# A change to a kernel

A Trainium2 kernel in raw Bass. Each change is traced through the code before it is run; then its result is given, and at the end why.

## The inputs

From the reference program:

~~~python
kernel_name = 'mk_adaln_d1_jaxref_r4_ea3c21'
~~~

The reference program's inputs, by name, type and shape:

~~~text
L0_attn_x: float32 [2, 2048, 256]
L0_attn_norm_w: float32 [256]
L0_attn_W_in: float32 [1024, 256]
L0_attn_conv_w: float32 [512, 1, 4]
L0_attn_conv_b: float32 [512]
L0_attn_W_x: float32 [192, 512]
L0_attn_W_dt: float32 [512, 64]
L0_attn_b_dt: float32 [512]
L0_attn_A_log: float32 [512, 64]
L0_attn_Dp: float32 [512]
L0_attn_W_out: float32 [256, 512]
L0_ffn_ln1_w: float32 [256]
L0_ffn_ln1_b: float32 [256]
L0_ffn_ln2_w: float32 [256]
L0_ffn_ln2_b: float32 [256]
L0_ffn_smha_sim: float32 [256, 8]
L0_ffn_smha_gates: float32 [8]
L0_ffn_q_proj: float32 [8, 256, 128]
L0_ffn_k_proj: float32 [8, 256, 128]
L0_ffn_v_proj: float32 [8, 256, 128]
L0_ffn_o_proj: float32 [8, 128, 256]
L0_ffn_moe_sim: float32 [256, 8]
L0_ffn_moe_gates: float32 [8]
L0_ffn_w1: float32 [8, 256, 256]
L0_ffn_w2: float32 [8, 256, 256]
L0_c: float32 [2, 256]
L0_wmod: float32 [256, 1536]
~~~

## The kernel

This version passes the check below. Parts that the changes do not touch are left out, as marked.

~~~python
from contextlib import ExitStack
import numpy as np
import concourse.bass as bass
from concourse import mybir
P = 128
F32 = mybir.dt.float32
BF16 = mybir.dt.bfloat16
ALU = mybir.AluOpType
ACT = mybir.ActivationFunctionType
AX = mybir.AxisListType
ds = bass.ds
BANK = 512
EPS_LN = 1e-5
# ... lines 14 to 24 left out
def adaln_mamba_moe(nc, t, out, dbg=None):
    B, T, C = t["x"].shape
    KC = C // P
    DI = t["WinT"].shape[1] // 2
# ... lines 29 to 32 left out
    NT = T // P
    NTA = B * NT
# ... lines 35 to 42 left out
    GR = 4
    TPB = BANK // C
    NB = TPC // TPB
    with ExitStack() as whole:
        in_use = []
        def sem(name):
            in_use.append(nc.alloc_semaphore(name=name))
            return in_use[-1]
# ... lines 51 to 54 left out
        def sb(ctx, name, shape, dt=F32):
            return ctx.enter_context(nc.sbuf_tensor(name, shape, dt))
        def psum(ctx, name, shape, dt=F32):
            return ctx.enter_context(nc.psum_tensor(name, shape, dt))
        x_loaded = [sem(f"x_loaded{b}") for b in range(B)]
        u_dram = nc.dram_tensor("u_dram", [B, P, ND, T], F32).ap()
        c_dram = nc.dram_tensor("c_dram", [B, NS, T], F32).ap()
        resid = sb(whole, "resid", [P, NTA * C])
        mod = sb(whole, "mod", [P, B, 6, C])
# ... lines 64 to 68 left out
        chan = sb(whole, "chan", [P, ND, TAPS + 3])
        root = sb(whole, "root", [P, len(LOG1P)])
        st = sb(whole, "st", [P, NTA * 6])
        mean = sb(whole, "mean", [P, NTA])
        rstd = sb(whole, "rstd", [P, NTA])
# ... lines 74 to 79 stand in the diff
            c_bc = sb(ph, "c_bc", [P, B * KC, P])
            wmod = sb(ph, "wmod", [P, KC, 6 * C])
            gates = sb(ph, "gates", [P, 2, NE])
# ... lines 83 to 105 stand in the diff
                sp.dma_start(a_exp[:], t["A_log"].rearrange("(m p) n -> p m n", p=P)).then_inc(u_small, 16)
                sp.dma_start(norm_w[:], t["norm_w"].partition_broadcast(P)).then_inc(u_bc, 16)
                sp.dma_start(chan[:, :, 0:TAPS], t["conv_w"].rearrange("(m p) k -> p m k", p=P)).then_inc(u_bc, 16)
                for v, name in enumerate(("conv_b", "b_dt", "Dp")):
# ... lines 110 to 119 stand in the diff
                nc.gpsimd.memset(ident[:], 0.0).then_inc(u_ident, 1)
                for i, (_, shift, _) in enumerate(LOG1P):
                    nc.gpsimd.memset(root[:, i:i + 1], shift).then_inc(u_root, 1)
                pool.wait_ge(u_ident, 1)
                nc.gpsimd.affine_select(out=ident[:], in_=ident[:], compare_op=ALU.not_equal, fill=1.0, base=0,
# ... lines 125 to 149 stand in the diff
                        last = nc.tensor.matmul(ps_sim[:, s * NE:(s + 1) * NE], ones[:], sims2[:, s, k, :],
                                                start=(k == 0), stop=(k == KC - 1))
                last.then_inc(u_sim, 1)
            @block.vector
            def _(dve):
                nc.vector.memset(ones[:], 1.0).then_inc(u_dve, 1)
# ... lines 156 to 199 stand in the diff
                return ap.unsqueeze(2).to_broadcast([P, n, NE])
            then(nc.vector.tensor_scalar_max(red[:, 0, :], red[:, 0, :], 1e-12))
            then(nc.vector.reciprocal(rnorm[:, lo:lo + n], red[:, 0, :]))
            then(nc.vector.tensor_tensor(lg[:], psl.rearrange("p (t e) -> p t e", e=NE),
                                         per_token(rnorm[:, lo:lo + n]), ALU.mult))
            then(nc.vector.tensor_tensor(lg[:], lg[:], sig[:, which, :].unsqueeze(1).to_broadcast([P, n, NE]),
                                         ALU.subtract))
            for k in range(2):
                cur = l2 if k else lg
                then(nc.vector.tensor_reduce(red[:, 1 + k, :], cur[:], AX.X, ALU.max))
                then(nc.vector.tensor_tensor(one[:], cur[:], per_token(red[:, 1 + k, :]), ALU.is_ge))
                then(nc.vector.tensor_tensor(key[:], one[:], rank[:].unsqueeze(1).to_broadcast([P, n, NE]), ALU.mult))
                then(nc.vector.tensor_reduce(red[:, 3, :], key[:], AX.X, ALU.max))
                then(nc.vector.tensor_tensor(one[:] if k else mask[:], key[:], per_token(red[:, 3, :]), ALU.is_equal))
                if k == 0:
                    then(nc.vector.scalar_tensor_tensor(out=l2[:], in0=mask[:], scalar=-1e4, in1=lg[:],
                                                        op0=ALU.mult, op1=ALU.add))
            then(nc.vector.tensor_tensor(mask[:], mask[:], one[:], ALU.add))
            then(nc.vector.tensor_scalar(red[:, 4, :], red[:, 1, :], 0.0, None, ALU.is_le))
            then(nc.vector.tensor_tensor(mask[:], mask[:], per_token(red[:, 4, :]), ALU.mult))
# ... lines 220 to 223 left out
            return nc.vector.tensor_tensor(l2[:], lg[:], per_token(red[:, 5, :]), ALU.subtract)
        def gate_weights(then, which, lo, n, gb):
            l2, mask, red = gb["l2"], gb["mask"], gb["red"]
            out_w = rw[:, which, lo * NE:(lo + n) * NE].rearrange("p (t e) -> p t e", e=NE)
            then(nc.vector.tensor_tensor(l2[:], l2[:], mask[:], ALU.mult))
            then(nc.vector.tensor_reduce(red[:, 3, :], l2[:], AX.X, ALU.add))
            then(nc.vector.reciprocal(red[:, 4, :], red[:, 3, :]))
            then(nc.vector.tensor_tensor(out_w, l2[:], red[:, 4, :].unsqueeze(2).to_broadcast([P, n, NE]), ALU.mult))
        for b in range(B):
            lo = b * NT
            with ExitStack() as seq:
# ... lines 235 to 237 left out
                duT = sb(seq, f"duT{b}", [P, NT, DI])
                bT = sb(seq, f"bT{b}", [P, NT, NS])
                early = seq.enter_context(ExitStack())
                win = sb(early, f"win{b}", [P, KC, DI])
                wx = sb(early, f"wx{b}", [P, ND, DTR + 2 * NS])
                wdt = sb(early, f"wdt{b}", [DTR, DI])
                with ExitStack() as ph:
                    u = sb(ph, f"u{b}", [P, ND, T])
                    dtb = sb(ph, f"dtb{b}", [DTR + NS, T])
# ... lines 247 to 259 stand in the diff
                    nb = [ex[p // TPC][:, p % TPC * C:(p % TPC + 1) * C] for p in range(NBR)]
                    c_out = [duT[0:NS, NT - 2 + p, :] for p in range(2)]
                    ps_t = psum(ph, f"ps_t{b}", [P, 2, BANK])
                    ps_i = psum(ph, f"ps_i{b}", [P, 2, BANK])
                    ps_x = psum(ph, f"ps_x{b}", [P, 2, BANK])
# ... lines 265 to 273 stand in the diff
                    s_cs = [sem(f"c{b}_cs{c}") for c in range(CH)]
                    def chunk(c):
                        return slice(c * BANK, (c + 1) * BANK)
                    def unit(v):
                        c, mp = divmod(v, 2)
                        x = ring[v % DEEP]
                        pair = slice(2 * mp, 2 * mp + 2)
                        return c, 2 * mp, x, xd[:, pair, chunk(c)], u[:, pair, chunk(c)]
                    def two(buf):
                        return buf.rearrange("p (c n) -> p c n", c=2)
                    block = ph.enter_context(nc.Block())
                    @block.sync
                    def _(sp):
                        sp.dma_start(win[:], t["WinT"][:, 0:DI].rearrange("(k p) n -> p k n", p=P)).then_inc(s_w, 16)
                        sp.dma_start(wx[:], t["WxT"].rearrange("(k p) n -> p k n", p=P)).then_inc(s_w, 16)
                        sp.dma_start(wdt[:], t["WdtT"]).then_inc(s_w, 16)
                        if b + 1 < B:
                            sp.wait_ge(x_loaded[b + 1], 16 * (NT // GR))
# ... lines 292 to 300 left out
                    def _(pe):
                        def turn_normed(c):
                            for p in range(TPC):
                                i = c * TPC + p
                                pe.wait_ge(s_nb, i + 1)
                                if i >= 2:
                                    pe.wait_ge(s_cp, i - 1)
# ... lines 308 to 310 left out
                                last.then_inc(s_tr, 1)
                        def in_products(c):
                            pe.wait_ge(s_cp, (c + 1) * TPC)
                            for m in range(ND):
                                at = c * ND + m
                                if at >= 2:
                                    pe.wait_ge(s_xm, at - 1)
# ... lines 318 to 353 left out
                        def turn_du(v):
                            c, m0, _, _, _ = unit(v)
                            pe.wait_ge(s_du, v + 1)
                            if v == 0:
                                pe.wait_ge(s_cp, NT)
                            else:
                                pe.wait_ge(s_tuc, v)
                            for j in range(TPC):
                                at = c * BANK + j * P
                                for mm in range(2):
                                    last = nc.tensor.transpose(ps_t[:, j // 2, (2 * (j % 2) + mm) * P:(2 * (j % 2) + mm + 1) * P],
                                                               u[:, m0 + mm, at:at + P], ident[:])
# ... lines 366 to 368 left out
                        pe.wait_ge(s_w, 16 * 3)
# ... lines 370 to 392 left out
                        turn_du(3)
                        delta_products(6)
                        turn_du(4)
                        delta_products(7)
                        for v in range(5, NV):
# ... lines 398 to 407 stand in the diff
                                act.wait_ge(s_h, i + 1)
                                if i:
                                    act.wait_ge(s_sqn, i)
                                nc.scalar.activation(junk[:], h[c % HR][:, p * C:(p + 1) * C], ACT.Square,
                                                     accum_out=ssq[:, lo + i:lo + i + 1]).then_inc(s_sqn, 1)
                        def rms_root(c):
                            cols = slice(lo + c * TPC, lo + (c + 1) * TPC)
                            act.wait_ge(s_ms, c + 1)
                            nc.scalar.activation(rnorm[:, cols], rnorm[:, cols], ACT.Sqrt).then_inc(s_rt, 1)
                        def keep_normed(c):
                            for p in range(TPC):
                                i = c * TPC + p
                                act.wait_ge(s_tr, i + 1)
                                nc.scalar.activation(xnT[:, :, i * P:(i + 1) * P],
                                                     ps_t[:, i % 2, 0:KC * P].rearrange("p (k n) -> p k n", k=KC),
                                                     ACT.Copy).then_inc(s_cp, 1)
                        def keep_in(c):
                            for m in range(ND):
                                at = c * ND + m
                                act.wait_ge(s_mm, at + 1)
                                nc.scalar.activation(xd[:, m, c * BANK + TAPS - 1:(c + 1) * BANK + TAPS - 1],
                                                     ps_i[:, at % 2, :], ACT.Copy).then_inc(s_xm, 1)
                        def silu(c):
                            for m in range(ND):
                                act.wait_ge(s_cv, (c * TAPS + TAPS - 1) * ND + m + 1)
                                nc.scalar.activation(u[:, m, chunk(c)], u[:, m, chunk(c)], ACT.Silu,
                                                     bias=chan[:, m, TAPS:TAPS + 1]).then_inc(s_u, 1)
                        def keep_x(c):
                            act.wait_ge(s_dt, c + 1)
                            nc.scalar.activation(dtb[:, chunk(c)], ps_d[:, 0, :], ACT.Copy).then_inc(s_dtc, 1)
# ... lines 438 to 440 left out
                            nc.scalar.activation(c_out[c % 2], ps_d[0:NS, 1, :], ACT.Copy).then_inc(s_cc, 1)
                        def keep_b(c):
                            act.wait_ge(s_bt, c + 1)
                            nc.scalar.activation(bT[:, c * TPC:(c + 1) * TPC, :],
                                                 ps_d[:, 0, :].rearrange("p (j d) -> p j d", d=P)[:, :, DTR:DTR + NS],
                                                 ACT.Copy).then_inc(s_btc, 1)
                        def keep_du(v):
# ... lines 448 to 452 left out
                            nc.scalar.activation(duT[:, c * TPC:(c + 1) * TPC, m0 * P:(m0 + 2) * P],
                                                 ps_t[:].rearrange("p c (j d) -> p (c j) d", d=2 * P),
                                                 ACT.Copy).then_inc(s_tuc, 1)
                        def soften(v):
# ... lines 457 to 461 left out
                            for j in range(2):
                                act.wait_ge(s_x, 2 * v + j + 1)
# ... lines 464 to 468 left out
                            for i in range(NQ):
# ... lines 470 to 472 left out
                                    act.wait_ge(s_sq, k - 2)
                                nc.scalar.activation(square[k % 3][:], e[:], ACT.Square, bias=root[:, i:i + 1],
                                                     scale=LOG1P[i][0]).then_inc(s_sq, 1)
                                if i == 1 and v >= 2:
                                    keep_du(v - 2)
# ... lines 478 to 485 stand in the diff
                        squares(2)
                        rms_root(1)
                        squares(3)
                        keep_normed(0)
# ... lines 490 to 511 left out
                        keep_du(NV - 1)
                    @block.vector
                    def _(dve):
                        step = [0]
                        def then(ins):
# ... lines 517 to 534 stand in the diff
                                dve.wait_ge(s_nb, (c - HR + 1) * TPC)
                            for p in range(TPC):
                                i = lo + c * TPC + p
                                nc.vector.scalar_tensor_tensor(out=h[c % HR][:, p * C:(p + 1) * C], in0=tile(resid, i),
                                                               scalar=mean[:, i:i + 1], in1=mod[:, b, CA, :],
                                                               op0=ALU.subtract, op1=ALU.mult).then_inc(s_cen, 1)
                            for p in range(TPC):
                                i = lo + c * TPC + p
                                dve.wait_ge(s_cen, c * TPC + p + 1)
                                nc.vector.scalar_tensor_tensor(out=h[c % HR][:, p * C:(p + 1) * C],
                                                               in0=h[c % HR][:, p * C:(p + 1) * C],
                                                               scalar=rstd[:, i:i + 1], in1=mod[:, b, SA, :],
                                                               op0=ALU.mult, op1=ALU.add).then_inc(s_h, 1)
                        def rms_mean(c):
                            cols = slice(lo + c * TPC, lo + (c + 1) * TPC)
                            dve.wait_ge(s_sqn, (c + 1) * TPC)
                            nc.vector.tensor_scalar(rnorm[:, cols], ssq[:, cols], 1.0 / C, EPS_RMS,
                                                    ALU.mult, ALU.add).then_inc(s_ms, 1)
                        def rms_scale(c):
                            cols = slice(lo + c * TPC, lo + (c + 1) * TPC)
                            dve.wait_ge(s_rt, c + 1)
                            then(nc.vector.reciprocal(rnorm[:, cols], rnorm[:, cols]))
                            for p in range(TPC):
                                i = c * TPC + p
                                if i >= NBR:
                                    dve.wait_ge(s_tr, i - NBR + 1)
                                nc.vector.scalar_tensor_tensor(out=nb[i % NBR], in0=h[c % HR][:, p * C:(p + 1) * C],
                                                               scalar=rnorm[:, lo + i:lo + i + 1], in1=norm_w[:],
                                                               op0=ALU.mult, op1=ALU.mult).then_inc(s_nb, 1)
                        def convolve(c):
                            for k in range(TAPS):
                                for m in range(ND):
                                    at = (c * TAPS + k) * ND + m
                                    src = xd[:, m, c * BANK + k:(c + 1) * BANK + k]
                                    if k == 0:
                                        dve.wait_ge(s_xm, c * ND + m + 1)
                                        nc.vector.tensor_scalar(u[:, m, chunk(c)], src, chan[:, m, 0:1], None,
                                                                ALU.mult).then_inc(s_cv, 1)
                                    else:
                                        dve.wait_ge(s_cv, at - ND + 1)
# ... lines 575 to 590 stand in the diff
                        modulate(3)
                        rms_scale(1)
                        rms_mean(2)
                        rms_mean(3)
                        rms_scale(2)
                        rms_scale(3)
                        dve.wait_ge(s_zero, 1)
                        def soften(v):
                            c, m0, x, delta, part = unit(v)
                            done = v * (NQ + 1)
                            for j in range(2):
                                dve.wait_ge(s_ab, 2 * v + j + 1)
                                nc.vector.tensor_scalar(xd[:, m0 + j, chunk(c)], x[:, j, :],
                                                        chan[:, m0 + j, TAPS + 1:TAPS + 2], 0.0,
                                                        ALU.add, ALU.max).then_inc(s_rl, 1)
                            dve.wait_ge(s_ex, v + 1)
                            for i in range(NQ):
# ... lines 608 to 610 left out
                                nc.vector.scalar_tensor_tensor(out=poly[:], in0=square[(v * NQ + i) % 3][:],
                                                               scalar=LOG1P[i][2], in1=poly[:] if i else ex[v % 2][:],
                                                               op0=ALU.add, op1=ALU.mult).then_inc(s_d, 1)
                            dve.wait_ge(s_d, done + NQ)
                            dve.wait_ge(s_rl, 2 * v + 2)
                            nc.vector.tensor_tensor(delta, delta, two(poly[:]), ALU.add).then_inc(s_d, 1)
                            dve.wait_ge(s_us[c], 16)
                            dve.wait_ge(s_d, (v + 1) * (NQ + 1))
                            nc.vector.tensor_tensor(part, part, delta, ALU.mult).then_inc(s_du, 1)
# ... lines 620 to 628 left out
                with ExitStack() as ph:
# ... lines 630 to 659 left out
                    def _(pe):
                        pe.sem_inc(s_dBu, FREE_DBU)
                        pe.sem_inc(s_acc, FREE_ACC)
                        def b_products(c, n, q, first=False):
                            k = c * NS + n
                            pe.wait_ge(s_dbt, k + 1)
                            for f in range(NU):
                                if not first:
                                    pe.wait_ge(s_scan, k * ND - ND + (f + 1) * HB + FREE_SCAN)
                                for j in range(HB):
                                    m = f * HB + j
                                    for i in range(TPC):
                                        dst = dBu[f][:, j, i * P:(i + 1) * P]
                                        cols = slice(m * P, (m + 1) * P)
# ... lines 674 to 745 left out
                    def _(pool):
                        pool.sem_inc(s_hc, FREE_HC)
                        for k in range(CH * NS):
# ... lines 749 to 754 left out
                            nc.gpsimd.tensor_tensor(hc[w][:], hst[k % HR][:], cbc[r][:, w, :].unsqueeze(1)
                                                    .to_broadcast([P, ND, BANK]), ALU.mult).then_inc(s_hc, 1)
                    @block.vector
                    def _(dve):
# ... lines 759 to 761 left out
                        def step(c, n, q):
                            k = c * NS + n
                            for m in range(ND):
# ... lines 765 to 771 left out
                                nc.vector.tensor_tensor_scan(hst[k % HR][:, m, :], dA[q][:, m, :], dBu[f][:, j, :],
                                                             hlast[:, m, n:n + 1], ALU.mult, ALU.add).then_inc(s_scan, 1)
                        for c in range(CH):
                            for n in range(NS):
                                step(c, n, n % 2)
                with ExitStack() as ph:
                    wz = sb(ph, f"wz{b}", [P, KC, DI])
                    wo = sb(ph, f"wo{b}", [P, ND, C])
                    ur = [sb(ph, f"ur{b}_{p}", [P, ND, BANK]) for p in range(2)]
                    zs = [sb(ph, f"zs{b}_{p}", [P, ND, BANK]) for p in range(2)]
# ... lines 782 to 793 stand in the diff
                    def _(sp):
                        sp.dma_start(wz[:], t["WinT"][:, DI:2 * DI].rearrange("(k p) n -> p k n", p=P)).then_inc(s_wz, 16)
                        for c in range(CH):
                            if c >= 2:
                                sp.wait_ge(s_yg, (c - 1) * ND)
                            sp.dma_start(ur[c % 2][:], u_dram[b, :, :, c * BANK:(c + 1) * BANK]).then_inc(s_ur[c % 2], 16)
                            if c == 0:
                                sp.dma_start(wo[:], t["WoutT"].rearrange("(m p) n -> p m n", p=P)).then_inc(s_wo, 16)
                    @block.tensor
                    def _(pe):
                        def gate_and_turn(c):
                            for m in range(ND):
                                for i in range(TPC):
                                    if c and i == 0:
                                        pe.wait_ge(s_yd, (c - 1) * ND + m + 1)
                                    last = nc.tensor.transpose(psy[:, m, i * P:(i + 1) * P],
                                                               duT[:, c * TPC + i, m * P:(m + 1) * P], ident[:])
                                last.then_inc(s_yt, 1)
                                if c == 0 and m == 0:
                                    pe.wait_ge(s_wz, 16)
                                at = c * ND + m
                                if at >= 2:
                                    pe.wait_ge(s_zs, at - 1)
                                for k in range(KC):
                                    last = nc.tensor.matmul(psz[:, m % 2, :], wz[:, k, m * P:(m + 1) * P],
                                                            xnT[:, k, c * BANK:(c + 1) * BANK],
                                                            start=(k == 0), stop=(k == KC - 1))
                                last.then_inc(s_z, 1)
                        def out_products(c):
                            pe.wait_ge(s_yg, (c + 1) * ND)
                            for i in range(TPC):
                                if c and i % TPB == 0:
                                    pe.wait_ge(s_x, (c - 1) * NB + i // TPB + 1)
                                for m in range(ND):
                                    last = nc.tensor.matmul(pso[:, i, :], yg[:, m, i * P:(i + 1) * P], wo[:, m, :],
                                                            start=(m == 0), stop=(m == ND - 1))
                                if i % TPB == TPB - 1:
                                    last.then_inc(s_o, 1)
                        gate_and_turn(0)
                        pe.wait_ge(s_wo, 16)
# ... lines 834 to 837 left out
                    @block.scalar
                    def _(act):
                        for c in range(CH):
                            for m in range(ND):
                                act.wait_ge(s_z, c * ND + m + 1)
# ... lines 843 to 848 stand in the diff
                            dve.wait_ge(s_ur[c % 2], 16 * (c // 2 + 1))
                            for m in range(ND):
                                dve.wait_ge(s_yt, c * ND + m + 1)
                                nc.vector.scalar_tensor_tensor(out=ur[c % 2][:, m, :], in0=ur[c % 2][:, m, :],
                                                               scalar=chan[:, m, TAPS + 2:TAPS + 3], in1=psy[:, m, :],
                                                               op0=ALU.mult, op1=ALU.add).then_inc(s_yd, 1)
                        def gate(c):
                            if c:
                                dve.wait_ge(s_o, c * NB)
                            for m in range(ND):
                                dve.wait_ge(s_yd, c * ND + m + 1)
                                dve.wait_ge(s_zs, c * ND + m + 1)
                                nc.vector.tensor_tensor(yg[:, m, :], zs[c % 2][:, m, :], ur[c % 2][:, m, :],
                                                        ALU.mult).then_inc(s_yg, 1)
                        def modulate(c):
                            if c:
                                dve.wait_ge(s_x, c * NB)
                            for p in range(TPC):
                                i = lo + c * TPC + p
                                nc.vector.scalar_tensor_tensor(out=h[:, p, :], in0=tile(resid, i),
                                                               scalar=mean[:, i:i + 1], in1=mod[:, b, CA, :],
                                                               op0=ALU.subtract, op1=ALU.mult).then_inc(s_cen, 1)
                            for p in range(TPC):
                                i = lo + c * TPC + p
                                dve.wait_ge(s_cen, c * TPC + p + 1)
                                nc.vector.scalar_tensor_tensor(out=h[:, p, :], in0=h[:, p, :],
                                                               scalar=rstd[:, i:i + 1], in1=mod[:, b, SA, :],
                                                               op0=ALU.mult, op1=ALU.add).then_inc(s_h, 1)
                        def add_h(c):
                            dve.wait_ge(s_h, (c + 1) * TPC)
                            if c:
                                dve.wait_ge(s_r, c)
                            for n in range(NB):
                                tiles = slice(n * TPB, (n + 1) * TPB)
                                dve.wait_ge(s_o, c * NB + n + 1)
                                nc.vector.tensor_tensor(og[:, tiles, :], pso[:, tiles, :], h[:, tiles, :],
                                                        ALU.add).then_inc(s_x, 1)
                        def add_gated(c):
                            rows = resid[:, (lo + c * TPC) * C:(lo + (c + 1) * TPC) * C]
                            dve.wait_ge(s_x, (c + 1) * NB)
                            nc.vector.tensor_tensor(og[:], og[:], mod[:, b, GA, :].unsqueeze(1).to_broadcast([P, TPC, C]),
                                                    ALU.mult).then_inc(s_og, 1)
# ... lines 891 to 899 stand in the diff
                            add_h(c)
                            if c + 1 < CH:
                                gate(c + 1)
# ... lines 903 to 908 stand in the diff
            rw = sb(ffn, "rw", [P, 2, NTA * NE])
            vec = sb(ffn, "vec", [P, 4, C])
            with ExitStack() as att:
                qT = sb(att, "qT", [P, NTA * P])
                kT = sb(att, "kT", [P, NTA * P])
                va = sb(att, "va", [P, NTA * HD])
                with ExitStack() as pro:
                    GT = 8
                    NGR = NTA // GT
                    RING = 4
                    wq = sb(pro, "wq", [P, KC, NE, QKV])
                    n1T = sb(pro, "n1T", [P, KC, NTA * P])
                    nb = [sb(pro, f"f_nb{p}", [P, C]) for p in range(GT)]
                    junk = sb(pro, "f_junk", [P, C])
                    std = sb(pro, "f_std", [P, NTA])
                    diff = sb(pro, "f_diff", [P, NTA])
# ... lines 925 to 930 left out
                    (s_wq, s_vec, s_bn, s_d, s_ve, s_sd, s_c, s_h, s_cn, s_nb, s_sq, s_tr, s_cp, s_lg, s_ga, s_gx,
                     s_rank, s_q, s_comb, s_t, s_a) = (sem("f_" + n) for n in (
                         "wq", "vec", "bn", "d", "ve", "sd", "c", "h", "cn", "nb", "sq", "tr", "cp", "lg", "ga", "gx",
# ... lines 934 to 995 left out
                    def _(act):
                        roots = [0]
                        def root_of(lo):
                            roots[0] += 1
                            act.wait_ge(s_ve, roots[0])
                            nc.scalar.activation(std[:, lo:lo + GT], std[:, lo:lo + GT], ACT.Sqrt).then_inc(s_sd, 1)
# ... lines 1002 to 1055 left out
                    def _(dve):
                        step = [0]
                        def then(ins):
                            step[0] += 1
                            ins.then_inc(s_d, 1)
                            dve.wait_ge(s_d, step[0])
                        rows = [0, 0]
                        def stats(src, lo):
                            hi = lo + GT
                            for i in range(lo, hi):
                                rows[0] += 1
                                nc.vector.bn_stats(tile(st, i, 6), tile(src, i)).then_inc(s_bn, 1)
                            dve.wait_ge(s_bn, rows[0])
                            variance(then, std, diff, lo, hi)
                            nc.vector.tensor_tensor(std[:, lo:hi], std[:, lo:hi], diff[:, lo:hi],
                                                    ALU.add).then_inc(s_ve, 1)
                        def inverse(lo):
                            rows[1] += 1
                            dve.wait_ge(s_sd, rows[1])
                            then(nc.vector.reciprocal(rstd[:, lo:lo + GT], std[:, lo:lo + GT]))
# ... lines 1076 to 1159 left out
                with ExitStack() as ph:
# ... lines 1161 to 1180 left out
                    s_wp, s_mask, s_s, s_d, s_bias, s_e, s_tp, s_c, s_ri, s_pv, s_o, s_t, s_at, s_m, s_add = (
# ... lines 1182 to 1335 left out
            with ExitStack() as ph:
# ... lines 1337 to 1341 left out
                nb = [sb(ph, f"e_nb{p}", [P, C]) for p in range(TPC)]
                junk = sb(ph, "e_junk", [P, C])
                std = sb(ph, "e_std", [P, NTA])
                diff = sb(ph, "e_diff", [P, NTA])
# ... lines 1346 to 1424 left out
                def _(act):
                    def root_of(c):
                        act.wait_ge(s_ve, c + 1)
                        nc.scalar.activation(std[:, c * TPC:(c + 1) * TPC], std[:, c * TPC:(c + 1) * TPC],
                                             ACT.Sqrt).then_inc(s_sd, 1)
# ... lines 1430 to 1475 left out
                def _(dve):
                    step = [0]
                    def then(ins):
                        step[0] += 1
                        ins.then_inc(s_d, 1)
                        dve.wait_ge(s_d, step[0])
                    def stats(c):
                        lo, hi = c * TPC, (c + 1) * TPC
                        for i in range(lo, hi):
                            nc.vector.bn_stats(tile(st, i, 6), tile(hs, i)).then_inc(s_bn, 1)
                        dve.wait_ge(s_bn, hi)
                        variance(then, std, diff, lo, hi)
                        nc.vector.tensor_tensor(std[:, lo:hi], std[:, lo:hi], diff[:, lo:hi], ALU.add).then_inc(s_ve, 1)
                    def layer_norm(c):
                        lo, hi = c * TPC, (c + 1) * TPC
# ... lines 1491 to 1545 left out
                def _(pool):
                    for e in range(NE):
                        nc.gpsimd.memset(gb["rank"][:, e:e + 1], float(NE - e)).then_inc(s_rank, 1)
                    for c in range(NCH):
                        pool.wait_ge(s_f, c + 1)
                        cols = slice(c * (TPC * C), (c + 1) * (TPC * C))
# ... lines 1552 to 1578 left out
~~~

## The check

Each version is built for the chip and then run in the instruction-level simulator with its race detector on. The run must end, and the outputs must be finite and agree with the reference within bounds. A version can fail by a data race, a semaphore race, a deadlock, NaN or inf, wrong values, a read of memory that it has not written, or a refusal by the build. The simulator fills memory that was never written with NaN and refuses most reads of bytes that still belong to an earlier tile.

## Change 1, to the kernel above

~~~diff
--- before.py
+++ after.py
@@ -74,6 +74,17 @@
         ssq = sb(whole, "ssq", [P, NTA])
         rnorm = sb(whole, "rnorm", [P, NTA])
         SA, CA, GA, SB, CB, GB = range(6)
+        def tile(buf, i, width=C):
+            return buf[:, ds(i * width, width)]
+        def variance(then, std, diff, lo, hi):
+            _, mean0, cv0, _, mean1, cv1 = (st[:].rearrange("p (t s) -> p s t", s=6)[:, v, lo:hi] for v in range(6))
+            then(nc.vector.tensor_tensor(diff[:, lo:hi], mean0, mean1, ALU.subtract))
+            then(nc.vector.tensor_tensor(mean[:, lo:hi], mean0, mean1, ALU.add))
+            then(nc.vector.tensor_tensor(std[:, lo:hi], cv0, cv1, ALU.add))
+            then(nc.vector.scalar_tensor_tensor(out=diff[:, lo:hi], in0=diff[:, lo:hi], scalar=0.25,
+                                                in1=diff[:, lo:hi], op0=ALU.mult, op1=ALU.mult))
+            then(nc.vector.tensor_scalar_mul(mean[:, lo:hi], mean[:, lo:hi], 0.5))
+            then(nc.vector.tensor_scalar(std[:, lo:hi], std[:, lo:hi], 1.0 / C, EPS_LN, ALU.mult, ALU.add))
         with ExitStack() as ph:
             c_col = sb(ph, "c_col", [P, B, KC])
             c_silu = sb(ph, "c_silu", [P, B, KC])
@@ -83,23 +94,32 @@
             sims = sb(ph, "sims", [P, 2, KC, NE])
             sims2 = sb(ph, "sims2", [P, 2, KC, NE])
             simr = sb(ph, "simr", [P, 3, 2, NE])
-            gsign = sb(ph, "gsign", [P, B, C])
-            gmag = sb(ph, "gmag", [P, B, C])
             ones = sb(ph, "ones", [P, P])
             a_exp = sb(ph, "a_exp", [P, ND, NS])
+            std = sb(ph, "std", [P, NTA])
+            diff = sb(ph, "diff", [P, NTA])
             ps_mod = psum(ph, "ps_mod", [P, 6, BANK])
             ps_sim = psum(ph, "ps_sim", [P, BANK])
-            u_in, u_bc, u_small, u_root = sem("su_in"), sem("su_cbc"), sem("su_small"), sem("su_root")
-            u_ident, u_dve, u_silu, u_mm, u_sim, u_act = (sem("su_ident"), sem("su_dve"), sem("su_silu"),
-                                                          sem("su_mm"), sem("su_sim"), sem("su_act"))
+            u_c, u_in, u_bc, u_small, u_root = (sem("su_c"), sem("su_in"), sem("su_cbc"), sem("su_small"),
+                                                sem("su_root"))
+            u_bank, u_mod, u_bn, u_var, u_std = (sem("su_bank"), sem("su_mod"), sem("su_bn"), sem("su_var"), sem("su_std"))
+            u_x = [sem(f"su_x{i}") for i in range(NT // GR)]
+            u_ident, u_dve, u_silu, u_sim, u_act = (sem("su_ident"), sem("su_dve"), sem("su_silu"),
+                                                    sem("su_sim"), sem("su_act"))
             block = ph.enter_context(nc.Block())
             @block.sync
             def _(sp):
                 for b in range(B):
                     for k in range(KC):
                         sp.dma_start(c_col[:, b, k:k + 1],
-                                     t["c"][b, k * P:(k + 1) * P].unsqueeze(1)).then_inc(u_in, 16)
+                                     t["c"][b, k * P:(k + 1) * P].unsqueeze(1)).then_inc(u_c, 16)
                 sp.dma_start(wmod[:], t["wmod"].rearrange("(k p) n -> p k n", p=P)).then_inc(u_in, 16)
+                rows = t["x"].rearrange("b (t p) c -> p (b t) c", p=P)
+                def load_x(i):
+                    sp.dma_start(resid[:, i * C:(i + GR) * C].rearrange("p (t c) -> p t c", c=C),
+                                 rows[:, i:i + GR, :]).then_inc(u_x[i // GR] if i < NT else x_loaded[1], 16)
+                for i in range(0, NT, GR):
+                    load_x(i)
                 for s, name in enumerate(("smha", "moe")):
                     sp.dma_start(sims[:, s], t[name + "_sim"].rearrange("(k p) e -> p k e", p=P)).then_inc(u_small, 16)
                     sp.dma_start(gates[:, s, :], t[name + "_gates"].partition_broadcast(P)).then_inc(u_small, 16)
@@ -110,10 +130,8 @@
                     for m in range(ND):
                         sp.dma_start(chan[:, m, TAPS + v:TAPS + v + 1],
                                      t[name][m * P:(m + 1) * P].unsqueeze(1)).then_inc(u_bc, 16)
-                rows = t["x"].rearrange("b (t p) c -> p (b t) c", p=P)
-                for i in range(0, NTA, GR):
-                    sp.dma_start(resid[:, i * C:(i + GR) * C].rearrange("p (t c) -> p t c", c=C),
-                                 rows[:, i:i + GR, :]).then_inc(x_loaded[i // NT], 16)
+                for i in range(NT, NTA, GR):
+                    load_x(i)
                 sp.wait_ge(u_bc, 16 * (2 + 3 * ND))
             @block.gpsimd
             def _(pool):
@@ -125,25 +143,36 @@
                                         pattern=[[-1, P]], channel_multiplier=1).then_inc(u_ident, 1)
             @block.scalar
             def _(act):
-                act.wait_ge(u_in, 16 * (B * KC + 1))
+                def keep_bank(i):
+                    act.wait_ge(u_bank, i + 1)
+                    nc.scalar.activation(mod[:, i // 3, 2 * (i % 3):2 * (i % 3) + 2, :].rearrange("p s c -> p (s c)"),
+                                         ps_mod[:, i, :], ACT.Copy).then_inc(u_mod, 1)
+                act.wait_ge(u_c, 16 * B * KC)
                 nc.scalar.activation(c_silu[:], c_col[:], ACT.Silu).then_inc(u_silu, 1)
                 act.wait_ge(u_small, 16 * 5)
                 nc.scalar.activation(sig[:], gates[:], ACT.Sigmoid).then_inc(u_act, 1)
                 nc.scalar.activation(sims2[:], sims[:], ACT.Square).then_inc(u_act, 1)
                 nc.scalar.activation(a_neg[:], a_exp[:], ACT.Exp).then_inc(u_act, 1)
+                for i in range(3):
+                    keep_bank(i)
+                act.wait_ge(u_var, 1)
+                nc.scalar.activation(std[:, 0:NT], std[:, 0:NT], ACT.Sqrt).then_inc(u_std, 1)
+                for i in range(3, 6):
+                    keep_bank(i)
                 act.wait_ge(u_sim, 1)
                 nc.scalar.activation(simr[:, 0], ps_sim[:, 0:2 * NE].rearrange("p (s e) -> p s e", s=2),
                                      ACT.Sqrt).then_inc(u_act, 1)
             @block.tensor
             def _(pe):
                 pe.wait_ge(u_dve, 2)
+                pe.wait_ge(u_in, 16)
                 for b in range(B):
                     for n in range(3):
                         for k in range(KC):
                             last = nc.tensor.matmul(ps_mod[:, b * 3 + n, :], c_bc[:, b * KC + k, :],
                                                     wmod[:, k, n * BANK:(n + 1) * BANK],
                                                     start=(k == 0), stop=(k == KC - 1))
-                last.then_inc(u_mm, 1)
+                        last.then_inc(u_bank, 1)
                 pe.wait_ge(u_act, 2)
                 for s in range(2):
                     for k in range(KC):
@@ -156,44 +185,32 @@
                 dve.wait_ge(u_silu, 1)
                 nc.vector.tensor_copy(c_bc[:], c_silu[:].rearrange("p b k -> p (b k)").unsqueeze(2)
                                       .to_broadcast([P, B * KC, P])).then_inc(u_dve, 1)
-                dve.wait_ge(u_mm, 1)
-                nc.vector.tensor_copy(mod[:].rearrange("p b s c -> p (b s c)"),
-                                      ps_mod[:].rearrange("p n c -> p (n c)")).then_inc(u_dve, 1)
-                step = [3]
+                step = [2]
                 def then(ins):
                     step[0] += 1
                     ins.then_inc(u_dve, 1)
                     dve.wait_ge(u_dve, step[0])
-                dve.wait_ge(u_dve, 3)
-                for g in (GA, GB):
-                    then(nc.vector.tensor_scalar(gsign[:], mod[:, :, g, :], 0.0, 2.0, ALU.is_ge, ALU.mult))
-                    then(nc.vector.tensor_scalar_add(gsign[:], gsign[:], -1.0))
-                    then(nc.vector.tensor_tensor(gmag[:], gsign[:], mod[:, :, g, :], ALU.mult))
-                    then(nc.vector.scalar_tensor_tensor(out=mod[:, :, g, :], in0=gmag[:], scalar=0.25, in1=gsign[:],
-                                                        op0=ALU.max, op1=ALU.mult))
-                then(nc.vector.tensor_scalar_add(mod[:, :, CA, :], mod[:, :, CA, :], 1.0))
-                then(nc.vector.tensor_scalar_add(mod[:, :, CB, :], mod[:, :, CB, :], 1.0))
+                for i in range(NT):
+                    if i % GR == 0:
+                        dve.wait_ge(u_x[i // GR], 16)
+                    nc.vector.bn_stats(tile(st, i, 6), tile(resid, i)).then_inc(u_bn, 1)
+                dve.wait_ge(u_bn, NT)
+                variance(then, std, diff, 0, NT)
+                nc.vector.tensor_tensor(std[:, 0:NT], std[:, 0:NT], diff[:, 0:NT], ALU.add).then_inc(u_var, 1)
+                dve.wait_ge(u_mod, 1)
+                then(nc.vector.tensor_scalar_add(mod[:, 0, CA, :], mod[:, 0, CA, :], 1.0))
+                dve.wait_ge(u_std, 1)
+                then(nc.vector.reciprocal(rstd[:, 0:NT], std[:, 0:NT]))
                 dve.wait_ge(u_act, 4)
                 then(nc.vector.tensor_scalar_mul(a_neg[:], a_neg[:], -1.0))
                 then(nc.vector.tensor_scalar_max(simr[:, 1], simr[:, 0], 1e-12))
                 then(nc.vector.reciprocal(simr[:, 2], simr[:, 1]))
                 then(nc.vector.tensor_tensor(simn[:], sims[:], simr[:, 2].unsqueeze(2).to_broadcast([P, 2, KC, NE]),
                                              ALU.mult))
-        def tile(buf, i, width=C):
-            return buf[:, ds(i * width, width)]
         def gate_buffers(ctx, tag, n):
             shapes = {"lg": [P, n, NE], "l2": [P, n, NE], "mask": [P, n, NE], "one": [P, n, NE], "key": [P, n, NE],
                       "rank": [P, NE], "red": [P, 6, n]}
             return {name: sb(ctx, f"{tag}_{name}", shape) for name, shape in shapes.items()}
-        def variance(then, std, diff, lo, hi):
-            _, mean0, cv0, _, mean1, cv1 = (st[:].rearrange("p (t s) -> p s t", s=6)[:, v, lo:hi] for v in range(6))
-            then(nc.vector.tensor_tensor(diff[:, lo:hi], mean0, mean1, ALU.subtract))
-            then(nc.vector.tensor_tensor(mean[:, lo:hi], mean0, mean1, ALU.add))
-            then(nc.vector.tensor_tensor(std[:, lo:hi], cv0, cv1, ALU.add))
-            then(nc.vector.scalar_tensor_tensor(out=diff[:, lo:hi], in0=diff[:, lo:hi], scalar=0.25,
-                                                in1=diff[:, lo:hi], op0=ALU.mult, op1=ALU.mult))
-            then(nc.vector.tensor_scalar_mul(mean[:, lo:hi], mean[:, lo:hi], 0.5))
-            then(nc.vector.tensor_scalar(std[:, lo:hi], std[:, lo:hi], 1.0 / C, EPS_LN, ALU.mult, ALU.add))
         def gate_mask(then, which, lo, n, gb, psl):
             lg, l2, mask, one, key, rank, red = (gb[x] for x in ("lg", "l2", "mask", "one", "key", "rank", "red"))
             def per_token(ap):
@@ -247,13 +264,10 @@
                     UW = 2 * BANK
                     NV = CH * 2
                     NQ = len(LOG1P)
-                    HT = NT // 2
                     ex = [sb(ph, f"ex{b}_{p}", [P, UW]) for p in range(2)]
                     square = [sb(ph, f"square{b}_{p}", [P, UW]) for p in range(3)]
                     poly = sb(ph, f"poly{b}", [P, UW])
                     junk = sb(ph, f"junk{b}", [P, C])
-                    std = sb(ph, f"std{b}", [P, NTA])
-                    diff = sb(ph, f"diff{b}", [P, NTA])
                     h = square
                     HR = len(h)
                     NBR = 2 * TPC
@@ -265,9 +279,9 @@
                     ps_d = psum(ph, f"ps_d{b}", [P, 2, BANK])
                     ring = [ps_x, ps_i]
                     DEEP = len(ring)
-                    (s_w, s_bn, s_ve, s_sd, s_v, s_cen, s_h, s_sqn, s_ms, s_rt, s_nb, s_tr, s_cp, s_mm, s_xm, s_zero, s_cv,
+                    (s_w, s_v, s_cen, s_h, s_sqn, s_ms, s_rt, s_nb, s_tr, s_cp, s_mm, s_xm, s_zero, s_cv,
                      s_u, s_dt, s_cm, s_dtc, s_cc, s_x, s_ab, s_ex, s_rl, s_sq, s_d, s_du, s_bt, s_btc, s_tu, s_tuc) = (sem(f"c{b}_{n}") for n in
-                             ("w", "bn", "ve", "sd", "v", "cen", "h", "sqn", "ms", "rt", "nb", "tr", "cp", "mm", "xm",
+                             ("w", "v", "cen", "h", "sqn", "ms", "rt", "nb", "tr", "cp", "mm", "xm",
                               "zero", "cv", "u", "dt", "cm", "dtc", "cc", "x", "ab", "ex", "rl", "sq", "d", "du",
                               "bt", "btc", "tu", "tuc"))
                     s_us = [sem(f"c{b}_us{c}") for c in range(CH)]
@@ -398,10 +412,6 @@
                             turn_du(v)
                     @block.scalar
                     def _(act):
-                        def root_of(g):
-                            cols = slice(lo + g * HT, lo + (g + 1) * HT)
-                            act.wait_ge(s_ve, g + 1)
-                            nc.scalar.activation(std[:, cols], std[:, cols], ACT.Sqrt).then_inc(s_sd, 1)
                         def squares(c):
                             for p in range(TPC):
                                 i = c * TPC + p
@@ -478,8 +488,6 @@
                                 if i == 2 and v % 2 == 0 and v < NV - 2:
                                     keep_x(v // 2 + 1)
                                     keep_b(v // 2 + 1)
-                        root_of(0)
-                        root_of(1)
                         squares(0)
                         squares(1)
                         rms_root(0)
@@ -517,18 +525,6 @@
                             step[0] += 1
                             ins.then_inc(s_v, 1)
                             dve.wait_ge(s_v, step[0])
-                        def stats(g):
-                            first, end = lo + g * HT, lo + (g + 1) * HT
-                            for i in range(first, end):
-                                nc.vector.bn_stats(tile(st, i, 6), tile(resid, i)).then_inc(s_bn, 1)
-                            dve.wait_ge(s_bn, end - lo)
-                            variance(then, std, diff, first, end)
-                            nc.vector.tensor_tensor(std[:, first:end], std[:, first:end], diff[:, first:end],
-                                                    ALU.add).then_inc(s_ve, 1)
-                        def inverse(g):
-                            cols = slice(lo + g * HT, lo + (g + 1) * HT)
-                            dve.wait_ge(s_sd, g + 1)
-                            then(nc.vector.reciprocal(rstd[:, cols], std[:, cols]))
                         def modulate(c):
                             if c >= HR:
                                 dve.wait_ge(s_sqn, (c - HR + 1) * TPC)
@@ -575,16 +571,10 @@
                                         nc.vector.scalar_tensor_tensor(out=u[:, m, chunk(c)], in0=src,
                                                                        scalar=chan[:, m, k:k + 1], in1=u[:, m, chunk(c)],
                                                                        op0=ALU.mult, op1=ALU.add).then_inc(s_cv, 1)
-                        if b == 0:
-                            dve.wait_ge(x_loaded[0], 16 * (NT // GR))
                         nc.vector.memset(xd[:, :, 0:TAPS - 1], 0.0).then_inc(s_zero, 1)
-                        stats(0)
-                        stats(1)
-                        inverse(0)
                         modulate(0)
                         modulate(1)
                         rms_mean(0)
-                        inverse(1)
                         modulate(2)
                         rms_scale(0)
                         rms_mean(1)
@@ -782,12 +772,17 @@
                     yg = sb(ph, f"yg{b}", [P, ND, BANK])
                     og = sb(ph, f"og{b}", [P, TPC, C])
                     h = sb(ph, f"oh{b}", [P, TPC, C])
+                    if b == 0:
+                        gsign = sb(ph, "gsign", [P, B, C])
+                        gmag = sb(ph, "gmag", [P, B, C])
+                        std = sb(ph, "std1", [P, NTA])
+                        diff = sb(ph, "diff1", [P, NTA])
                     psz = psum(ph, f"psz{b}", [P, 2, BANK])
                     psy = psum(ph, f"psy{b}", [P, ND, BANK])
                     pso = psum(ph, f"pso{b}", [P, TPC, C])
-                    s_wz, s_wo, s_z, s_zs, s_yt, s_yd, s_yg, s_o, s_x, s_cen, s_h, s_og, s_r = (
+                    s_wz, s_wo, s_z, s_zs, s_yt, s_yd, s_yg, s_o, s_x, s_cen, s_h, s_og, s_r, s_v, s_bn, s_var, s_std = (
                         sem(f"o{b}_{n}") for n in
-                        ("wz", "wo", "z", "zs", "yt", "yd", "yg", "o", "x", "cen", "h", "og", "r"))
+                        ("wz", "wo", "z", "zs", "yt", "yd", "yg", "o", "x", "cen", "h", "og", "r", "v", "bn", "var", "std"))
                     s_ur = [sem(f"o{b}_ur{p}") for p in range(2)]
                     block = ph.enter_context(nc.Block())
                     @block.sync
@@ -843,6 +838,9 @@
                                 if c >= 2:
                                     act.wait_ge(s_yg, (c - 2) * ND + m + 1)
                                 nc.scalar.activation(zs[c % 2][:, m, :], psz[:, m % 2, :], ACT.Silu).then_inc(s_zs, 1)
+                        if b == 0:
+                            act.wait_ge(s_var, 1)
+                            nc.scalar.activation(std[:, NT:NTA], std[:, NT:NTA], ACT.Sqrt).then_inc(s_std, 1)
                     @block.vector
                     def _(dve):
                         def skip_u(c):
@@ -891,9 +889,34 @@
                             dve.wait_ge(s_og, c + 1)
                             nc.vector.tensor_tensor(rows, rows, og[:].rearrange("p t c -> p (t c)"),
                                                     ALU.add).then_inc(s_r, 1)
+                        step = [0]
+                        def then(ins):
+                            step[0] += 1
+                            ins.then_inc(s_v, 1)
+                            dve.wait_ge(s_v, step[0])
+                        def finish_modulation():
+                            for g in (GA, GB):
+                                then(nc.vector.tensor_scalar(gsign[:], mod[:, :, g, :], 0.0, 2.0, ALU.is_ge, ALU.mult))
+                                then(nc.vector.tensor_scalar_add(gsign[:], gsign[:], -1.0))
+                                then(nc.vector.tensor_tensor(gmag[:], gsign[:], mod[:, :, g, :], ALU.mult))
+                                then(nc.vector.scalar_tensor_tensor(out=mod[:, :, g, :], in0=gmag[:], scalar=0.25,
+                                                                    in1=gsign[:], op0=ALU.max, op1=ALU.mult))
+                            then(nc.vector.tensor_scalar_add(mod[:, 1, CA, :], mod[:, 1, CA, :], 1.0))
+                            then(nc.vector.tensor_scalar_add(mod[:, :, CB, :], mod[:, :, CB, :], 1.0))
+                        def next_stats():
+                            for i in range(NT, NTA):
+                                nc.vector.bn_stats(tile(st, i, 6), tile(resid, i)).then_inc(s_bn, 1)
+                            dve.wait_ge(s_bn, NT)
+                            variance(then, std, diff, NT, NTA)
+                            nc.vector.tensor_tensor(std[:, NT:NTA], std[:, NT:NTA], diff[:, NT:NTA],
+                                                    ALU.add).then_inc(s_var, 1)
                         modulate(0)
+                        if b == 0:
+                            finish_modulation()
                         skip_u(0)
                         gate(0)
+                        if b == 0:
+                            next_stats()
                         for c in range(CH):
                             if c + 1 < CH:
                                 skip_u(c + 1)
@@ -903,6 +926,9 @@
                             add_gated(c)
                             if c + 1 < CH:
                                 modulate(c + 1)
+                        if b == 0:
+                            dve.wait_ge(s_std, 1)
+                            then(nc.vector.reciprocal(rstd[:, NT:NTA], std[:, NT:NTA]))
             retire_semaphores()
         with ExitStack() as ffn:
             hs = sb(ffn, "hs", [P, NTA * C])
~~~

### Trace

1. The diff, hunk by hunk.
   - `tile` and `variance` move above the setup phase.
   - Setup drops `gsign` and `gmag`, gains `std` and `diff`, drops `u_mm`, and adds `u_c, u_bank, u_mod, u_bn, u_var, u_std` and `u_x`.
   - SP: the `c_col` loads count on `u_c`. The first half of x loads early on `u_x`, the second half late on `x_loaded[1]`.
   - ACT copies `ps_mod` bank by bank into `mod` and takes the root of `std[:, 0:NT]`.
   - PE waits on `u_in` and signals `u_bank` per bank.
   - DVE does the statistics of batch 0, one `+1` on `mod[:, 0, CA, :]`, and `rstd[:, 0:NT]`.
   - The inner phase loses `HT`, `std`, `diff`, `s_bn`, `s_ve`, `s_sd`, `root_of`, `stats`, `inverse` and the `x_loaded[0]` wait.
   - The output phase gains, for `b == 0`, four buffers, `finish_modulation`, `next_stats`, an ACT root and a reciprocal. It also gains `s_v, s_bn, s_var, s_std`.

2. Sizes. `modulate(0)` to `modulate(3)` cover four chunks of TPC tiles. `turn_du` cuts a chunk of BANK = 512 columns into pieces of P, so TPC = 4 and NT = 16. Six banks hold B × 6C, and `x_loaded[1]` and `mod[:, 1, ...]` imply B = 2, so C = 256, KC = 2 and NTA = 32. GR = 4 gives four `u_x` semaphores with one DMA each, and four DMAs on `x_loaded[1]`.

3. SP counts. `u_c` receives B·KC = 4 DMAs, and ACT waits for `16 * B * KC` = 64, the full total. `u_in` receives only `wmod`, and PE waits for 16. `u_small` receives two sims, two gates and `a_exp`, five in all, against `16 * 5`. `u_bc` receives `norm_w`, `conv_w` and 3·ND against `16 * (2 + 3 * ND)`. Each `u_x[i // GR]` belongs to one DMA, so a wait of 16 means that DMA has fully landed. No partial count from another transfer can satisfy any of these.

4. Does PE start with its operands written? `c_bc` comes from DVE's second `u_dve` increment and `ones` from the first; `pe.wait_ge(u_dve, 2)` covers both. `wmod` was formerly covered through ACT's wait on `u_in`; now `pe.wait_ge(u_in, 16)` covers it directly. DVE's third increment of `u_dve` comes only in `variance`, on the same in-order queue behind the copy. The wait for 2 therefore cannot be met ahead of the copy.

5. Bank copy, trips 0, 3 and 5. Trip 0 waits for `u_bank` 1, reads bank 0 and writes `mod[:, 0, 0:2]`, which is SA and CA of batch 0. Trip 3 waits for 4 and writes `mod[:, 1, 0:2]`. Trip 5 waits for 6 and writes `mod[:, 1, 4:6]`. Source and destination are 512 wide, and the column order matches b·3+n. Can PE be in the bank that ACT reads? After raising `u_bank` to i+1, PE writes only bank i+1 or later, then `ps_sim`, a separate 512-column fp32 bank. removed The Trainium skill's PSUM page lets ScalarE read PSUM while TensorE writes another bank, and that is the case here.

6. Statistics in setup. Before i = 0, 4, 8 and 12 DVE waits for the matching `u_x`. Sixteen `bn_stats` raise `u_bn` to 16, and `dve.wait_ge(u_bn, NT)` closes the read of `st`. In `variance` every operation goes through `then`, which waits `step` 3 to 8 on `u_dve`; starting from `step = [2]` is right after two increments. The last add writes `std` and raises `u_var`. ACT waits for it, takes the root in place and raises `u_std`; DVE's reciprocal waits for that. The Vector page's warning about a same-engine read-after-write is heeded throughout.

7. Can setup lock? DVE stops first on `u_silu`, then `u_x`, both independent of its later work. ACT copies banks 0–2, which need only PE, `u_dve` at 2 and `wmod`. It then needs `u_var`, which DVE raises before it waits for `u_mod` 1 or `u_std`. ACT goes on to banks 3–5, then `u_sim`; PE needs `u_act` 2, raised earlier by `sig` and `sims2`. DVE's `u_act` 4 is met by the fourth increment, the `simr` root. There is no cycle.

8. Is `mod` touched by two engines at once? DVE adds 1 to `mod[:, 0, CA, :]` after `u_mod` 1, the copy that wrote it. ACT's later copies write other slots. DVE's `u_act` 4 follows all six copies on ACT's FIFO, so every slot of `mod` is written before DVE finishes setup.

9. Inner phase, b = 0. `modulate` reads `resid` tiles 0–15, which DVE itself waited for through `u_x`; `mean` and `rstd` 0–15, each finished by `then`; and `mod[:, 0, CA]` with its 1 added, plus SA unadjusted. The removed `x_loaded[0]` wait has no remaining printed partner, so nothing waits on a semaphore that stays at zero. `s_v` now counts only the reciprocals in `rms_scale`, and `step` counts the same ones. ACT's order still opens with `squares(0)`, fed by `modulate(0)`; the removed roots took their own waits with them. Lines 292 to 300 are left out, so any further use there is unseen.

10. Output phase, b = 0. Is resid 16–31 loaded when `next_stats` reads it? SP waited `x_loaded[1]` ≥ 64 in the inner block of b = 0, two blocks earlier; the old b = 1 statistics stood on the same wait. Does this rest on blocks ordering engines? Only SP waits for `u_bc`, in setup, yet DVE reads `norm_w` in `rms_scale` of the inner block, so the kernel is built on that ordering. `next_stats` makes 16 increments and waits for 16, then writes `mean` and `std` columns 16–31, while `modulate` of b = 0 reads columns 0–15.

11. Is a gate read before it is clamped, or adjusted twice? `GA` is read first in `add_gated(0)`, after `finish_modulation`, whose every step ends in a `then` wait. `modulate(0)`, just before it, reads only batch 0 SA and CA, while `finish_modulation` writes GA, GB, CA of batch 1 and CB. CA of batch 0 got its 1 in setup and batch 1 gets it here. For b = 1 neither function runs, so nothing is applied twice. A printed earlier reader of GA, GB or CB does not exist; the scan phase is partly left out.

12. ACT and the end of that block. ACT waits for `s_var` only after all its Silu trips. Those depend on `s_yg`, which DVE's `gate` raises without needing `s_std`. DVE waits for `s_std` after its last `add_gated`. `rstd[:, 16:32]` is then written through `then`, before b = 1 reads it. No cycle appears.

13. Names and space. `std1`, `diff1`, `gsign` and `gmag` are live once. The output phase grows by 2048 + 2048 + 128 + 128 = 4352 bytes per partition. Its printed buffers come to 57,344, beside `resid` 32,768, `duT` 32,768, `mod` 12,288 and others such as `xnT` and `bT`, together below about 208 KiB. In the b = 1 closures `std` is used only under `b == 0`: `next_stats` names it, but is called only there. About ten more semaphores leave the printed total under the 256 on the core, of which some are reserved.

14. Weighing. Every new read has a closing wait, no count disagrees, and the arithmetic is the old arithmetic moved. The riskiest new access is `next_stats` reading the second half of `resid`, closed by `sp.wait_ge(x_loaded[b + 1], 16 * (NT // GR))` in an earlier block. The forecast is that the version passes, with the left-out lines as the remaining doubt.

Verdict before the run: it passes the check (chance of passing: 90 in 100).

### Result

The version passed the check. It also gave the right result on a Trainium2 chip.

## Why change 1 passed

A near version failed with a semaphore race:

~~~text
SemaphoreRace: DVE (I-147) waits for semaphore $100 x_loaded0 >= 16, which can be met by SP (I-57) (incremented it to 16) and also by SP (I-60) (incremented it to 64): on hardware the wait may pass after either.
~~~

From that version to this one:

~~~diff
--- before.py
+++ after.py
@@ -104,4 +104,5 @@
                                                 sem("su_root"))
             u_bank, u_mod, u_bn, u_var, u_std = (sem("su_bank"), sem("su_mod"), sem("su_bn"), sem("su_var"), sem("su_std"))
+            u_x = [sem(f"su_x{i}") for i in range(NT // GR)]
             u_ident, u_dve, u_silu, u_sim, u_act = (sem("su_ident"), sem("su_dve"), sem("su_silu"),
                                                     sem("su_sim"), sem("su_act"))
@@ -117,5 +118,5 @@
                 def load_x(i):
                     sp.dma_start(resid[:, i * C:(i + GR) * C].rearrange("p (t c) -> p t c", c=C),
-                                 rows[:, i:i + GR, :]).then_inc(x_loaded[i // NT], 16)
+                                 rows[:, i:i + GR, :]).then_inc(u_x[i // GR] if i < NT else x_loaded[1], 16)
                 for i in range(0, NT, GR):
                     load_x(i)
@@ -192,5 +193,5 @@
                 for i in range(NT):
                     if i % GR == 0:
-                        dve.wait_ge(x_loaded[0], 16 * (i // GR + 1))
+                        dve.wait_ge(u_x[i // GR], 16)
                     nc.vector.bn_stats(tile(st, i, 6), tile(resid, i)).then_inc(u_bn, 1)
                 dve.wait_ge(u_bn, NT)
~~~

The easiest place to break is the start of `bn_stats` in setup, because it now runs while the x loads are still landing. Four DMAs fill `resid` tiles 0–15, four tiles each, and DVE reads each group as soon as its own wait passes.

The line that keeps this right is `u_x = [sem(f"su_x{i}") for i in range(NT // GR)]`, with `.then_inc(u_x[i // GR] ...)` and `dve.wait_ge(u_x[i // GR], 16)`. Each semaphore has one incrementing DMA, so 16 can only mean that this load has landed.

The near version put all four loads on `x_loaded[0]` and waited for `16 * (i // GR + 1)`. The message names the pair: the wait for 16 could be met by SP I-57 and also by SP I-60, which brought the count to 64.

The rule comes from the message and from the Trainium skill's DMA page: DMAs on the 16 engines finish independently, and the increments of two in flight can fill one count early, so a load that is waited for on its own needs a semaphore that no other load in flight increments, unless every increment the wait does not count is ordered after the wait or after the increments it counts.

The second half may share `x_loaded[1]`, since its only printed wait is for the full 64: `sp.wait_ge(x_loaded[b + 1], 16 * (NT // GR))`. That wait stands two blocks before `next_stats` reads tiles 16–31.

The trace in hindsight. Step 3 decided it: `u_x` has one DMA per semaphore, which is exactly what the near version lacked. The recount agrees: four first-half loads, `u_var` after `step` 3 to 8, 57,344 printed bytes and 4,352 added. Step 14 ranked `next_stats` as the riskiest access, while the near run broke at the wait that step 3 had closed. Step 9 noted lines 292 to 300 as unseen, and steps 10 and 11 leaned on printed lines of partly omitted phases; the pass settles those doubts for the simulator, and the right result on the chip agrees.

To carry over. When a change starts consuming a multi-DMA load piece by piece instead of waiting for the whole total, check that each partial wait is on a semaphore that only that piece's DMA increments, or that every increment the wait does not count is ordered after the wait or after the increments it counts.
